# A change to a kernel

A Trainium2 kernel in raw Bass. Each change is traced through the code before it is run; then its result is given, and at the end why.

## The inputs

From the reference program:

~~~python
kernel_name = 'mk_perceiver_d2_seqx_r8_8c9abf'
~~~

The reference program's inputs, by name, type and shape:

~~~text
x: float32 [8, 32, 512]
ctx_4096: float32 [8, 512, 512]
L0_xattn_W_lin1: float32 [64, 256]
L0_xattn_b_lin1: float32 [64]
L0_xattn_W_lin2: float32 [64, 256]
L0_xattn_b_lin2: float32 [64]
L0_xattn_W_conv1: float32 [32, 64]
L0_xattn_W_conv2: float32 [64, 64]
L0_xattn_W_conv3: float32 [32, 128]
L0_attn_Wq: float32 [512, 4096]
L0_attn_bq: float32 [4096]
L0_attn_Wk: float32 [512, 4096]
L0_attn_bk: float32 [4096]
L0_attn_Wv: float32 [512, 4096]
L0_attn_bv: float32 [4096]
L0_attn_Wo: float32 [4096, 512]
L0_attn_bo: float32 [512]
L0_attn_gq: float32 [4096]
L0_attn_gk: float32 [4096]
L0_ffn_U1: float32 [512, 128]
L0_ffn_V1: float32 [128, 2752]
L0_ffn_U2: float32 [1376, 128]
L0_ffn_V2: float32 [128, 512]
L0_ffn_b1: float32 [2752]
L0_ffn_b2: float32 [512]
L1_xattn_Wq: float32 [512, 512]
L1_xattn_Wk: float32 [512, 128]
L1_xattn_Wv: float32 [512, 128]
L1_xattn_Wo: float32 [512, 512]
L1_attn_Lambda_ri: float32 [64, 2]
L1_attn_p_ri: float32 [64, 2]
L1_attn_q_ri: float32 [64, 2]
L1_attn_Vc_ri: float32 [64, 64, 2]
L1_attn_Ct_ri: float32 [1, 64, 2]
L1_attn_Bp: float32 [64, 1]
L1_attn_D: float32 [1]
L1_attn_log_step: float32 [1]
L1_ffn_w1: float32 [1792, 512]
L1_ffn_mean_w1: float32 [1792, 512]
L1_ffn_w2: float32 [512, 1792]
L1_ffn_mean_w2: float32 [512, 1792]
L1_ffn_w3: float32 [1792, 512]
L1_ffn_mean_w3: float32 [1792, 512]
~~~

## The kernel

This version passes the check below. Parts that the changes do not touch are left out, as marked.

~~~python
from contextlib import ExitStack
import numpy as np
import concourse.bass as bass
from concourse import mybir
F32 = mybir.dt.float32
F16 = mybir.dt.float16
BF16 = mybir.dt.bfloat16
I32 = mybir.dt.int32
ALU = mybir.AluOpType
ACT = mybir.ActivationFunctionType
AX = mybir.AxisListType
P = 128
B, C, N = 8, 32, 512
ROWS = B * C
RT = ROWS // P
KC = N // P
QB = P // C
METHODS = 4
WIN = 10
NUM_BITS = 10
CONSTANTS = ("ident", "iota", "headmask", "rowsof", "mask", "mask0", "times", "kvmask")
class Steps:
    def __init__(self, eng, sem, base=0):
        self.eng, self.sem, self.base, self.n = eng, sem, base, 0
    def __call__(self, ins):
        self.n += 1
        ins.then_inc(self.sem, 1)
        self.eng.wait_ge(self.sem, self.base + self.n)
# ... lines 29 to 48 left out
    def sb(self, name, shape, dt=F32):
        return self.stack.enter_context(self.nc.sbuf_tensor(f"{self.name}_{name}", shape, dt))
    def ps(self, name, shape):
        bank = self.stack.enter_context(self.nc.psum_tensor(f"{self.name}_{name}", [P, N], F32))
        seen = bank[0:shape[0], 0:int(np.prod(shape[1:]))]
        if len(shape) == 3:
            return seen.rearrange("p (a b) -> p a b", b=shape[2])
        if len(shape) == 4:
            return seen.rearrange("p (a b c) -> p a b c", b=shape[2], c=shape[3])
        return seen
    def sem(self, name):
        handle = self.nc.alloc_semaphore(f"{self.name}_{name}")
        USED.append(handle)
        return handle
def phase_setup(nc, T, D):
    with Scope(nc, "setup") as s:
        loaded = s.sem("loaded")
        with nc.Block() as block:
            @block.sync
            def _(sp):
                sp.dma_start(T["x"][:], D["x"].rearrange("b c n -> (b c) n").rearrange("(t p) n -> p t n", p=P)).then_inc(loaded, 16)
                for name in CONSTANTS:
                    sp.dma_start(T[name][:], D[name]).then_inc(loaded, 16)
                sp.wait_ge(loaded, 16 * (1 + len(CONSTANTS)))
            @block.vector
            def _(dve):
                nc.vector.memset(T["ones"][:], 1.0)
def phase_layernorm(nc, T, name, early=None):
    with Scope(nc, name) as s:
        stats = s.sb("stats", [P, RT, 6])
        mv = s.sb("mv", [P, RT, 2])
        std = s.sb("std", [P, RT])
        var = s.sb("var", [P, RT])
        rstd = s.sb("rstd", [P, RT])
        room = s.sb("room", [P, RT])
        turned = [s.ps(f"turned{t}", [P, KC * P]) for t in range(RT)]
        step, var_ready, std_ready, xn_ready, turn_ready = (s.sem(n) for n in ("step", "var", "std", "xn", "turn"))
        with nc.Block() as block:
            @block.sync
            def _(sp):
                if early:
                    early(sp)
# ... lines 91 to 106 left out
            def _(act):
                act.wait_ge(var_ready, 1)
                nc.scalar.activation(std[:], var[:], ACT.Sqrt).then_inc(std_ready, 1)
                act.wait_ge(turn_ready, 2)
                nc.scalar.copy(T["xnT"][:, :, P:2 * P], turned[1][:].rearrange("p (c r) -> p c r", c=KC))
            @block.tensor
            def _(pe):
                for t in range(RT):
                    pe.wait_ge(xn_ready, t + 1)
                    for c in range(KC):
                        last = nc.tensor.transpose(turned[t][:, c * P:(c + 1) * P], T["xn"][:, t, c * P:(c + 1) * P], T["ident"][:])
                    last.then_inc(turn_ready, 1)
class ContextKV:
    def __init__(self, nc, s, D):
        self.nc, self.D = nc, D
# ... lines 122 to 127 left out
        self.weights_in, self.made, self.copied = s.sem("kvw"), s.sem("kvmade"), s.sem("kvcopied")
# ... lines 129 to 131 left out
        D = self.D
# ... lines 133 to 182 left out
def phase_sort(nc, T, D):
    with Scope(nc, "sort") as s:
        rows = s.sb("rows", [C, N])
        pts = s.sb("pts", [P, 3 * B, KC])
        loaded = s.sem("loaded")
# ... lines 188 to 192 left out
        low = s.sb("low", [C, 2])
        high = s.sb("high", [C, 2])
# ... lines 195 to 200 left out
        S = s.sb("S", [P, 3, METHODS, BT], I32)
# ... lines 202 to 208 left out
        HALF = METHODS // 2 * BT
# ... lines 210 to 213 left out
        one = s.sb("one", [P, 1], BF16)
        order = s.sb("order", [P, METHODS * B, KC])
        ties = s.sb("ties", [P, METHODS * B, KC])
        earlier = s.sb("earlier", [P, KC, N])
# ... lines 218 to 220 left out
        (step, low_ready, low_out, low_in, key_ready, keyT_ready, turned, keys_out, lstep, earlier_ready) = (
            s.sem(n) for n in ("step", "low", "lowout", "lowin", "key", "keyT", "turned", "keysout", "lstep", "earlier"))
# ... lines 223 to 237 left out
            def _(sp):
                def late_keys(sp):
                    move_keys(sp, 1)
                context.move(sp, late_keys)
            @block.gpsimd
            def _(pool):
                go = Steps(pool, lstep)
                go(nc.gpsimd.memset(earlier[:], 1.0))
                go(nc.gpsimd.memset(later[:], 1.0))
                go(nc.gpsimd.affine_select(out=earlier[:], in_=earlier[:], compare_op=ALU.is_gt, fill=0.0, base=0,
                                           pattern=[[P, KC], [-1, N]], channel_multiplier=1))
                go(nc.gpsimd.affine_select(out=later[:], in_=later[:], compare_op=ALU.is_gt, fill=0.0, base=0,
                                           pattern=[[-P, KC], [1, N]], channel_multiplier=-1))
                nc.gpsimd.tensor_tensor(earlier[:], earlier[:], later[:], ALU.subtract).then_inc(earlier_ready, 1)
# ... lines 252 to 394 left out
BLK = 12
SUBS = 2
SUB = BLK // SUBS
SPAN = SUB + WIN - 1
SROWS = SUB * WIN
STEP = 64
MROWS = (SUBS - 1) * STEP + SROWS
PAIRBLK = 2
SB = PAIRBLK * BLK
PAD = WIN // 2
BLOCKS = -(-N // BLK)
SBS = -(-BLOCKS // PAIRBLK)
NP = BLOCKS * BLK
EXT = 528
HEADS = 4
# ... lines 410 to 416 left out
            def _(pe):
                for t in range(RT):
                    for c in range(KC):
                        last = nc.tensor.transpose(turned[t][:, c * P:(c + 1) * P], T[src][:, t, c * P:(c + 1) * P], T["ident"][:])
                    last.then_inc(turn_ready, 1)
            @block.vector
            def _(dve):
                dve.wait_ge(turn_ready, 1)
                nc.vector.tensor_copy(T[dst][:, :, 0:P], turned[0][:].rearrange("p (c r) -> p c r", c=KC))
            @block.scalar
            def _(act):
                act.wait_ge(turn_ready, 2)
                nc.scalar.copy(T[dst][:, :, P:2 * P], turned[1][:].rearrange("p (c r) -> p c r", c=KC))
def phase_order(nc, T, D, src, srcT, W, name, load_weights):
    with Scope(nc, name) as s:
# ... lines 432 to 434 left out
        own = [s.sb(f"own{u}", [P, 3, KC, C], BF16) for u in range(2)]
# ... lines 436 to 441 left out
        ext, F4 = W["ext"], W["F4"]
        MT = METHODS * KC
        with nc.Block() as block:
            @block.sync
            def _(sp):
                sp.dma_start(feat_d.rearrange("(t p n) -> p t n", p=P, n=N), T[src][:]).then_inc(feat_out, 16)
                sp.wait_ge(feat_out, 16)
                for m in range(METHODS):
                    sp.dma_start(F4[m * C:(m + 1) * C, :, 0:N], feat_d.rearrange("(b c n) -> c b n", c=C, n=N)).then_inc(feat_in, 16)
                load_weights(sp)
                sp.wait_ge(feat_in, 16 * METHODS)
# ... lines 453 to 479 left out
            def _(dve):
                vec = nc.vector
                with dve.Fori(0, B // 2) as pair:
                    for u in range(2):
                        b = pair * 2 + u
                        for t in range(KC):
                            for m in range(METHODS):
                                i = t * METHODS + m
                                dve.wait_ge(place_used, pair * (2 * MT) + (u * MT + i + 1))
                                vec.tensor_scalar(place[i % RING][:], W["iota"][:],
                                                  T["rank"][:, bass.ds((b * KC) + (m * B * KC + t), 1)], None,
                                                  ALU.is_equal).then_inc(place_ready, 1)
            @block.tensor
            def _(pe):
                pe.sem_inc(place_used, RING)
                with pe.Fori(0, B // 2) as pair:
                    for u in range(2):
                        pe.wait_ge(own_ready, pair * 2 + (u + 1))
                        pe.wait_ge(order_out, pair * 2 + (u + 1))
                        for t in range(KC):
                            for m in range(METHODS):
                                i = t * METHODS + m
                                pe.wait_ge(place_ready, pair * (2 * MT) + (u * MT + i + 1))
# ... lines 503 to 508 left out
            def _(act):
                act.sem_inc(order_out, 2)
                for t in range(RT):
                    for k in range(3):
# ... lines 513 to 515 left out
                        nc.scalar.copy(piece[t][:, k], before).then_inc(piece_ready, 1)
                with act.Fori(0, B // 2) as pair:
                    for u in range(2):
                        act.wait_ge(place_used, pair * (2 * MT) + (RING + (u + 1) * MT))
                        nc.scalar.copy(ext[:, bass.ds(pair * 2 + u, 1), PAD:PAD + N],
                                       ordered[u][:].unsqueeze(1)).then_inc(order_out, 1)
class WindowWeights:
    def __init__(self, s, D, which, O):
        self.D, self.which, self.O = D, which, O
        self.lin = s.sb("lin", [64, 256])
        self.convT = s.sb("convT", [64, O])
        self.bl = s.sb("bl", [64, 1])
        self.loaded = s.sem("loaded")
    def load(self, sp):
        D, which = self.D, self.which
# ... lines 531 to 542 stand in the diff
    tail = EXT - N
# ... lines 544 to 576 stand in the diff
                    for c in range(CHUNKS):
                        size = P if c < KC else tail
                        at = slice(c * P, c * P + size)
                        if i >= 2:
                            pe.wait_ge(v_copied, i - 1)
                        for r in range(QB):
                            per = QB // banks
                            mm = nc.tensor.matmul(vp[i % 2][r // per][0:size, r % per].rearrange("p h o -> p (h o)"),
# ... lines 585 to 634 stand in the diff
                    size = P if i % CHUNKS < KC else tail
                    per = QB // banks
                    act.wait_ge(v_made, i + 1)
# ... lines 638 to 644 stand in the diff
            def _(sp):
                for q in range(HALVES):
                    for c in range(CHUNKS):
# ... lines 648 to 657 stand in the diff
                    sp.wait_ge(written[u], len(range(u, HALVES * CHUNKS, 3)) * 16)
TB = HALVES * SBS
VPART = 4
VPARTS = -(-SBS // VPART)
VRING = 2
GROUP = 2
GROUPS = -(-SBS // GROUP)
SCORE_LAG, SUM_LAG, TURN_LAG = 1, 2, 3
def phase_window_attention(nc, T, D, W, O, name):
    G = O // C
    NG = B * O // P
    K = HEADS * SPAN
    HC = QB * HEADS
    ext, F4 = W["ext"], W["F4"]
# ... lines 672 to 674 left out
    with Scope(nc, name) as s:
        diff = [s.sb(f"diff{u}", [P, QB, SB, WIN], F16) for u in range(2)]
        centred = [s.sb(f"centred{u}", [MROWS, PAIRBLK * HC, SPAN]) for u in range(2)]
        prob = [s.sb(f"prob{u}", [MROWS, PAIRBLK * HC, SPAN]) for u in range(3)]
        pnorm = [s.sb(f"pnorm{u}", [MROWS, PAIRBLK * QB, STEP]) for u in range(2)]
        top = [s.sb(f"top{u}", [MROWS, PAIRBLK * HC]) for u in range(2)]
# ... lines 681 to 689 stand in the diff
        mv = s.sb("mv", [P, NG, 2])
        var = s.sb("var", [P, NG])
# ... lines 692 to 708 stand in the diff
                    if 0 <= t - lag < TB:
                        body(t - lag)
# ... lines 711 to 721 stand in the diff
                        before = part - VRING
                        sp.wait_ge(out_ready, min((before // VPARTS) * SBS + (before % VPARTS + 1) * VPART,
                                                  (before // VPARTS + 1) * SBS))
                    at = (q * EXT + k0 * SB) * row
                    for a in range(2):
# ... lines 727 to 738 stand in the diff
                    q, k, u, size = g // SBS, g % SBS, g % 2, blocks_of(g) * BLK
                    if g >= 2:
                        pool.wait_ge(score_ready, g - 1)
                    bs = slice(q * QB, (q + 1) * QB)
                    e = ext[:, bs, k * SB:k * SB + size]
                    spread = bass.AP(e.tensor, e.offset, [list(x) for x in e.ap] + [[1, WIN]])
                    f = F4[:, bs, k * SB:k * SB + size]
                    ins = nc.gpsimd.tensor_tensor(diff[u][:, :, 0:size], spread, f.unsqueeze(3).to_broadcast([P, QB, size, WIN]),
                                                  ALU.subtract)
                    if k == 0:
                        go = Steps(pool, pstep, q * 2 * PAD)
                        for n in range(PAD):
# ... lines 751 to 754 left out
                            centre = F4[:, bs, n:n + 1]
                            go(nc.gpsimd.tensor_tensor(diff[u][:, :, n, 0:w], e0, centre.to_broadcast([P, QB, w]), ALU.subtract))
                            ins = nc.gpsimd.tensor_tensor(diff[u][:, :, n, w:WIN], last.to_broadcast([P, QB, WIN - w]),
                                                          centre.to_broadcast([P, QB, WIN - w]), ALU.subtract)
                    ins.then_inc(diff_ready, 1)
                def normalise(g):
# ... lines 761 to 764 left out
                    nc.gpsimd.tensor_tensor(pnorm[g % 2][:, 0:n, 0:K].rearrange("p r (h w) -> p r h w", w=SPAN),
                                            prob[g % 3][:, 0:n * HEADS].rearrange("p (r h) w -> p r h w", h=HEADS),
                                            inv[g % 2][:, 0:n * HEADS].rearrange("p (r h) -> p r h", h=HEADS).unsqueeze(3)
                                            .to_broadcast([MROWS, n, HEADS, SPAN]), ALU.mult).then_inc(norm_done, 1)
# ... lines 769 to 778 left out
            def _(pe):
                def scores(g):
                    q, k, u = g // SBS, g % SBS, g % 2
                    if k == 0:
                        pe.wait_ge(high_ready, q + 1)
                        pe.wait_ge(low_ready, q + 1)
# ... lines 785 to 790 left out
                    for blk in range(n):
                        for r in range(QB):
                            for part, last in ((hi, False), (lo, True)):
                                for b in range(SUBS):
                                    sub = blk * BLK + b * SUB
                                    at = k * SB + sub
# ... lines 797 to 801 left out
                def turn(g):
# ... lines 803 to 806 left out
                    for x in range(blocks_of(g) * 2):
                        mm = nc.tensor.transpose(probP[u][:, x, :], pnorm[u][:, 2 * x:2 * x + 2].rearrange("p r w -> p (r w)"),
                                                 T["ident"][0:MROWS, 0:MROWS])
                    mm.then_inc(turned, 1)
# ... lines 811 to 837 stand in the diff
            def _(act):
                def exponent(g):
                    n = blocks_of(g) * HC
                    act.wait_ge(sub_done, g + 1)
# ... lines 842 to 844 left out
                def bring(g):
# ... lines 846 to 849 left out
                    nc.scalar.copy(probT[u][:, 0:n * MROWS], probP[u][:, 0:n].rearrange("p x m -> p (x m)")).then_inc(copied, 1)
                def second_half(g):
# ... lines 852 to 855 left out
                    at = slice(QB, 2 * QB)
                    if i % 2 == 0:
                        ins = nc.scalar.mul(hi[1][:, :, h, :], ext[:, at, :], T["headmask"][:, h:h + 1])
                        if h == HEADS - 1:
                            ins.then_inc(high_ready, 1)
                    else:
                        ins = nc.scalar.mul(lo[1][:, :, h, :], W["lo"][:, at, :], T["headmask"][:, h:h + 1])
                        if h == HEADS - 1:
                            ins.then_inc(low_ready, 1)
                for h in range(HEADS // 2):
                    ins = nc.scalar.mul(hi[0][:, :, h, :], ext[:, 0:QB, :], T["headmask"][:, h:h + 1])
                ins.then_inc(high_ready, 1)
# ... lines 868 to 871 left out
            def _(dve):
# ... lines 873 to 894 left out
                def inverse(g):
                    n = blocks_of(g) * HC
                    dve.wait_ge(sum_done, g + 1)
# ... lines 898 to 900 left out
                def take(g):
# ... lines 902 to 905 left out
                    points = min((k + 1) * SB, N) - n0
                    dve.wait_ge(out_ready, g + 1)
                    for grp in range(G):
                        made = outP[(q * GROUPS + group) % 2][grp][:, 0:points * WIN]
                        vec.bn_stats(stats[:, q * G + grp, group, :], made)
                        ins = vec.tensor_reduce(best[:, q * G + grp, n0:n0 + points], made.rearrange("p (n i) -> p n i", i=WIN),
                                                AX.X, ALU.max)
                    ins.then_inc(taken, 1)
                for h in range(HEADS // 2, HEADS):
                    vec.tensor_scalar(hi[0][:, :, h, :], ext[:, 0:QB, :], T["headmask"][:, h:h + 1], None, ALU.mult)
                for h in range(HEADS):
                    ins = vec.tensor_scalar(lo[0][:, :, h, :], W["lo"][:, 0:QB, :], T["headmask"][:, h:h + 1], None, ALU.mult)
                ins.then_inc(low_ready, 1)
                ticks((SUM_LAG, sums), (SCORE_LAG, top_of), (SUM_LAG, inverse), (SCORE_LAG, shift), (TURN_LAG + 1, take))
                dve.wait_ge(taken, HALVES * GROUPS)
                tail = s.sem("tail")
                go = Steps(dve, tail)
                for g in range(NG):
                    go(vec.bn_aggr(mv[:, g, :], stats[:, g].rearrange("p c k -> p (c k)")))
                vec.tensor_scalar(var[:], mv[:, :, 1], 1e-5, None, ALU.add).then_inc(var_ready, 1)
# ... lines 926 to 933 stand in the diff
    with Scope(nc, "conv3") as s:
        w = s.sb("w", [P, 4, P])
        acc = [s.ps(f"acc{t}", [P, N]) for t in range(RT)]
        stats = s.sb("stats", [P, RT, 6])
        mv = s.sb("mv", [P, RT, 2])
        var, std, rstd, room = (s.sb(n, [P, RT]) for n in ("var", "std", "rstd", "room"))
        y = s.sb("y", [P, RT, N])
        z = s.sb("z", [P, RT, N])
        loaded, made, var_ready, std_ready, step = (s.sem(n) for n in ("loaded", "made", "var", "std", "step"))
        with nc.Block() as block:
            @block.vector
            def _(dve):
                vec = nc.vector
                go = Steps(dve, step)
                for t in range(RT):
                    dve.wait_ge(made, t + 1)
                    go(vec.bn_stats(stats[:, t, :], acc[t][:]))
                    go(vec.bn_aggr(mv[:, t, :], stats[:, t, :]))
                vec.tensor_scalar(var[:], mv[:, :, 1], 1e-5, None, ALU.add).then_inc(var_ready, 1)
                dve.wait_ge(std_ready, 1)
# ... lines 954 to 961 left out
            def _(act):
                act.wait_ge(var_ready, 1)
                nc.scalar.activation(std[:], var[:], ACT.Sqrt).then_inc(std_ready, 1)
            @block.sync
            def _(sp):
                sp.dma_start(w[:], D["conv3"].rearrange("p (k o) -> p k o", o=P)).then_inc(loaded, 16)
            @block.tensor
            def _(pe):
                pe.wait_ge(loaded, 16)
                for t in range(RT):
                    nc.tensor.matmul(acc[t][:], w[:, 0], T["xn"][:, t, :], start=True, stop=False)
                    nc.tensor.matmul(acc[t][:], w[:, 1], f1[:, t, :], start=False, stop=False)
                    nc.tensor.matmul(acc[t][:], w[:, 2], f2[:, 2 * t, :], start=False, stop=False)
                    nc.tensor.matmul(acc[t][:], w[:, 3], f2[:, 2 * t + 1, :], start=False, stop=True).then_inc(made, 1)
QH, HD = 32, 128
# ... lines 977 to 988 left out
        loaded, qk_made, v_made, qk_used, v_used, squared, summed, cleared = (
            s.sem(n) for n in ("loaded", "qk", "v", "qkused", "vused", "squared", "summed", "clear"))
# ... lines 991 to 1005 left out
                def _(sp):
                    with sp.Fori(0, QH // 2 - 1) as j:
                        for u in range(2):
                            sp.wait_ge(v_made, j * 2 + (u + 1))
                            load(sp, j * 2 + (u + 2), u)
# ... lines 1011 to 1033 left out
                def _(pool):
                    nc.gpsimd.memset(attT[:], 0.0)
# ... lines 1036 to 1072 left out
            std = ph.sb("std", [P, RT, 1 + C])
            inv = ph.sb("inv", [P, RT, 1 + C])
            room = ph.sb("room", [P, RT, 1 + C])
            top = ph.sb("top", [P, RT * QH])
# ... lines 1077 to 1140 left out
                def _(pool):
                    for i in range(4):
                        place(pool, nc.gpsimd.tensor_copy, i, SHARES[0])
                @block.scalar
                def _(act):
                    act.wait_ge(rms_ready, 1)
                    nc.scalar.activation(std[:], rms[:], ACT.Sqrt).then_inc(root_ready, 1)
                    for i in range(5):
                        if i < 4:
                            act.wait_ge(centred, i + 1)
                            a = att[:, i * HH:(i + 1) * HH, :]
                            nc.scalar.activation(a, a, ACT.Exp).then_inc(exp_done, 1)
                        if i >= 1:
                            place(act, nc.scalar.copy, i - 1, SHARES[1])
# ... lines 1155 to 1166 left out
                def _(sp):
                    sp.dma_start(bo[:], bass.AP(D["bo"].tensor, 0, [[0, P], [1, N]])).then_inc(bo_in, 16)
                    for u in range(4):
                        sp.dma_start(wo[u][:], D["Wo"][u * P:(u + 1) * P, :]).then_inc(wo_in[u], 16)
                    kernel.load(sp)
                    with sp.Fori(0, QH // 4 - 1) as j:
                        for u in range(4):
                            sp.wait_ge(wo_used, j * 4 + (u + 1))
                            sp.dma_start(wo[u][:], D["Wo"][bass.ds(j * (4 * P) + (u + 4) * P, P), :]).then_inc(wo_in[u], 16)
                    kernel.store(sp)
# ... lines 1177 to 1199 left out
                def _(act):
                    kernel.step_size(act)
# ... lines 1202 to 1217 left out
FF, RANK = 1376, 128
FCH = -(-FF // P)
# ... lines 1220 to 1232 left out
        loaded, p_made, p_taken, g_made, g_act, hid_ready, z_used, z_taken, o_made, step = (
            s.sem(n) for n in ("loaded", "pm", "pt", "gm", "ga", "hid", "zu", "zt", "om", "step"))
        size = [min(P, FF - j * P) for j in range(FCH)]
# ... lines 1236 to 1274 left out
            def _(act):
                act.wait_ge(loaded, 16 * 6)
                for j in range(FCH):
                    act.wait_ge(g_made, j + 1)
                    if j >= 2:
                        act.wait_ge(hid_ready, j - 1)
                    nc.scalar.activation(act_g[j % 2][0:size[j], :], gP[j % 2][0:size[j], 0, :], ACT.Silu,
                                         bias=b1[0:size[j], 0, j:j + 1]).then_inc(g_act, 1)
# ... lines 1283 to 1301 left out
KVH, XD = 8, 16
# ... lines 1303 to 1306 left out
PART = WN // B
class BinaryWeights:
    def __init__(self, nc, keep, D):
        self.nc, self.D = nc, D
# ... lines 1311 to 1315 left out
        self.size = s.sb("size", [P, PART], BF16)
# ... lines 1317 to 1319 left out
        cols = bass.ds(b * PART, PART)
# ... lines 1321 to 1339 left out
        ins = self.nc.scalar.activation(self.sign[:, i, bass.ds(b * PART, PART)], self.raw[u][:, i, :], ACT.Sign)
# ... lines 1341 to 1352 left out
        probT = [s.sb(f"probT{u}", [P, N]) for u in range(2)]
# ... lines 1354 to 1362 left out
            s.sem(n) for n in ("loaded", "qm", "qt", "qb", "score", "top", "exp", "turned", "tt",
                               "mixed", "inv", "outs", "ot", "otk", "final"))
# ... lines 1365 to 1380 left out
            def _(sp):
                with sp.Fori(0, B // 2 - 1) as j:
                    for u in range(2):
                        sp.wait_ge(mixed, j * (2 * KVH) + (u + 1) * KVH)
                        load(sp, j * 2 + (u + 2), u)
                        weights.load_again(sp, j * 2 + (u + 2), u)
                weights.loaded(sp)
# ... lines 1388 to 1533 left out
        self.nc, self.D = nc, D
        self.g0 = room[:, 0:2 * N].rearrange("p (a n) -> p a n", n=N)
        self.cols = s.sb("cols", [P, 14])
# ... lines 1537 to 1553 left out
        D = self.D
        def spread(name, n):
            return bass.AP(D[name].tensor, 0, [[0, P], [1, n]])
        for dst, src in ((self.g0[:].rearrange("p a n -> p (a n)"), spread("s4g0", 2 * N)), (self.cols[:], D["s4cols"]),
                         (self.pcol[:], D["s4p"]), (self.vc[:], D["s4vc"]), (self.bp[:], D["s4bp"]), (self.cT[:], D["s4c"]),
                         (self.ft[:], D["s4ft"]), (self.lstep[:], spread("s4step", 1))):
# ... lines 1560 to 1587 left out
        vec = self.nc.vector
        go = Steps(dve, self.go_s)
        mul, add, sub = ALU.mult, ALU.add, ALU.subtract
# ... lines 1591 to 1606 left out
        go(vec.scalar_tensor_tensor(out=self.v8[:, 0, :], in0=self.vri[:, 1, :], scalar=nupper, in1=self.prod[:, 0, :], op0=mul, op1=add))
        go(vec.tensor_scalar(self.prod[:, 1, :], self.vri[:, 1, :], lower, None, mul))
        vec.scalar_tensor_tensor(out=self.v8[:, 1, :], in0=self.vri[:, 0, :], scalar=upper, in1=self.prod[:, 1, :], op0=mul, op1=add
                                 ).then_inc(self.v8_ready, 1)
# ... lines 1611 to 1620 left out
        go(vec.scalar_tensor_tensor(out=self.tmp[:], in0=self.di[:], scalar=nupper, in1=self.tmp[:], op0=mul, op1=add))
# ... lines 1622 to 1649 left out
        at = self.c4[0][:], self.c4[1][:]
# ... lines 1651 to 1658 left out
        loaded = s.sem("loaded")
# ... lines 1660 to 1667 left out
            def _(pe):
                pe.wait_ge(loaded, 32)
                for t in range(RT):
                    for c in range(KC):
                        mm = nc.tensor.matmul(yP[t][:], T["xnT"][:, c, t * P:(t + 1) * P], toep[:, c, :], start=(c == 0), stop=(c == KC - 1))
                    mm.then_inc(y_made, 1)
            @block.vector
            def _(dve):
                vec = nc.vector
                go = Steps(dve, go_s)
                dve.wait_ge(loaded, 32)
                for t in range(RT):
                    go(vec.scalar_tensor_tensor(out=T["x"][:, t, :], in0=T["xn"][:, t, :], scalar=dvec[:], in1=T["x"][:, t, :],
                                                op0=ALU.mult, op1=ALU.add))
                for t in range(RT):
                    dve.wait_ge(y_made, t + 1)
                    y = yP[t]
                    back = bass.AP(y.tensor, y.offset + N - 1, [list(y.ap[0]), [-1, N]])
                    go(vec.tensor_tensor(T["x"][:, t, :], back, T["x"][:, t, :], ALU.add))
def phase_binary_ffn(nc, T, weights):
    with Scope(nc, "ffn1") as s:
# ... lines 1689 to 1692 left out
        sumP = s.ps("sum", [P, 3])
        gP = [s.ps(f"gp{u}", [P, 2, ROWS]) for u in range(2)]
        oP = [s.ps(f"op{t}", [P, N]) for t in range(RT)]
        total_ready, sum_made, mean_ready, w_ready, g_made, g_act, hid_ready, o_used, step = (
            s.sem(n) for n in ("tot", "sm", "mr", "wr", "gm", "ga", "hid", "ou", "step"))
# ... lines 1698 to 1701 left out
        with nc.Block() as block:
            @block.scalar
            def _(act):
                for j in range(FIC):
                    act.wait_ge(g_made, j + 1)
                    if j >= 2:
                        act.wait_ge(hid_ready, j - 1)
                    nc.scalar.activation(act_g[j % 2][:], gP[j % 2][:, 0, :], ACT.Silu).then_inc(g_act, 1)
# ... lines 1710 to 1731 left out
            def _(dve):
# ... lines 1733 to 1745 left out
                for j in range(FIC):
# ... lines 1747 to 1751 left out
                    vec.tensor_tensor(hid[j % 2][:], gP[j % 2][:, 1, :], act_g[j % 2][:], ALU.mult).then_inc(hid_ready, 1)
# ... lines 1753 to 1756 left out
def phase_points(nc, T, D):
    with Scope(nc, "points") as s:
# ... lines 1759 to 1762 left out
        with Scope(nc, "win") as w:
            W = {"ext": w.sb("ext", [P, B, EXT]), "F4": w.sb("F4", [P, B, NP]), "iota": T["iota"]}
            for stage, (O, src, srcT, new) in enumerate(((C, "xn", "xnT", f1), (2 * C, "f1", "f1T", f2))):
                with Scope(nc, f"stage{stage}") as v:
                    if stage:
                        T["f1"] = f1
# ... lines 1769 to 1774 stand in the diff
                        phase_order(nc, T, D, src, srcT, W, f"order{stage}", weights.load)
                        phase_window_weights(nc, T, D, W, stage, O, weights, f"weights{stage}")
                    phase_window_attention(nc, T, D, W, O, f"attend{stage}")
        phase_conv3(nc, T, D, f1, f2)
# ... lines 1779 to 1781 left out
        T = {
            "x": s.sb("x", [P, RT, N]),
            "xn": s.sb("xn", [P, RT, N]),
            "xnT": s.sb("xnT", [P, KC, ROWS]),
            "ident": s.sb("ident", [P, P]),
            "ones": s.sb("ones", [P, P]),
            "iota": s.sb("iota", [P, N], F16),
            "headmask": s.sb("headmask", [P, HEADS]),
# ... lines 1790 to 1810 left out
                def _(sp):
                    sp.dma_start(D["out"].rearrange("b c n -> (b c) n").rearrange("(t p) n -> p t n", p=P), T["x"][:]).then_inc(stored, 16)
                    sp.wait_ge(stored, 16)
def window_constants():
    ok = np.zeros((2, PAIRBLK, SUBS, SUB, SPAN), bool)
    rows = np.zeros((P, P), np.float32)
# ... lines 1817 to 1836 left out
def kernel(**inputs):
    import ml_dtypes
    import numpy as _np
    import concourse.bacc as _bacc
    from concourse import mybir as _mybir
    from concourse.bass_utils import run_bass_kernel_spmd as _run
    a = {k: _np.asarray(v) for k, v in inputs.items()}
# ... lines 1844 to 1852 stand in the diff
    heads = (_np.arange(P)[:, None] % C // 8 == _np.arange(HEADS)).astype(_np.float32)
    g0, cc, ft = state_space_constants()
    half = _np.zeros((P, 4), _np.float32)
    half[:NS, 0], half[NS:, 1], half[NS:, 2] = 1, 1, -1
    def two(v):
        return _np.tile(v, (2, 1))
    arrays = {
        "x": a["x"],
        "ctx_4096": ctx,
        "pts": ctx[:, :3, :].reshape(8, 3, 4, 128).transpose(3, 1, 0, 2).reshape(128, 96),
        "ident": _np.eye(P, dtype=_np.float32),
        "iota": _np.broadcast_to(_np.arange(N), (P, N)).astype(_np.float16),
        "headmask": heads,
# ... lines 1866 to 1872 stand in the diff
        "convT0": a["L0_xattn_W_conv1"].T, "convT1": a["L0_xattn_W_conv2"].T,
        "conv3": conv3.reshape(P, 4 * P),
        "Wq": a["L0_attn_Wq"], "Wk": a["L0_attn_Wk"], "Wv": a["L0_attn_Wv"], "Wo": a["L0_attn_Wo"], "bo": a["L0_attn_bo"],
# ... lines 1876 to 1888 left out
        "s4vc": _np.tile(a["L1_attn_Vc_ri"].transpose(1, 2, 0), (1, 1, 2)),
        "s4bp": a["L1_attn_Bp"], "s4D": a["L1_attn_D"], "s4step": a["L1_attn_log_step"],
        **{f"f{k or 'w'}": _np.stack([a[f"L1_ffn_{k + '_' * bool(k)}{n}"].T.reshape(-1, P, w).transpose(1, 0, 2).reshape(P, WN)
                                      for n, w in (("w1", FI), ("w3", FI), ("w2", N))], axis=1) for k in ("", "mean")},
# ... lines 1893 to 1899 stand in the diff
    for name, v in arrays.items():
        sent[f"in_{name}_dram"] = _np.ascontiguousarray(v)
        D[name] = nc.dram_tensor(f"in_{name}_dram", v.shape, _mybir.dt.from_np(v.dtype), kind="ExternalInput").ap()
    for name, n in scratch.items():
        D[name] = nc.dram_tensor(name, [n], _mybir.dt.float32, kind="Internal").ap()
# ... lines 1905 to 1908 left out
~~~

## The check

Each version is built for the chip and then run in the instruction-level simulator with its race detector on. The run must end, and the outputs must be finite and agree with the reference within bounds. A version can fail by a data race, a semaphore race, a deadlock, NaN or inf, wrong values, a read of memory that it has not written, or a refusal by the build. The simulator fills memory that was never written with NaN and refuses most reads of bytes that still belong to an earlier tile. The race detector takes semaphore waits and drains, with what follows from them, as order. Queue order serves between TensorE's matmuls and transposes, except in the row-tile case below; on another engine it does not order a compute instruction's write after an earlier compute instruction's read, whatever the distance. It also counts as data races, when nothing orders them, two engines on one PSUM bank and 32-partition quadrant, reads included; two matmuls from different row tiles of one tiling mode into one bank and quadrant; and two Pool instructions in which different Q7 cores both read or both write the same 16 partitions, the cores being counted from each operand's start partition. A wait on an engine's compute instruction covers its earlier compute instructions. Most reads of SBUF or PSUM bytes last written under another tensor's name are refused, padding included.

## Change 1, to the kernel above

~~~diff
--- before.py
+++ after.py
@@ -531,12 +531,10 @@
         sp.dma_start(self.lin[:], D[f"lin{which}"]).then_inc(self.loaded, 16)
         sp.dma_start(self.convT[:], D[f"convT{which}"]).then_inc(self.loaded, 16)
         sp.dma_start(self.bl[:], D[f"blin{which}"].rearrange("(p o) -> p o", o=1)).then_inc(self.loaded, 16)
-PARTS = HEADS + 1
 CHUNKS = KC + 1
 HALVES = B // QB
 def value_rows(D, O):
-    row = PARTS * QB * O
-    return D["scratch_values"].tensor, row
+    return D["scratch_values"].tensor, HEADS * QB * O
 def phase_window_weights(nc, T, D, W, which, O, L, name):
     perm = PERM[which]
     ext, F4 = W["ext"], W["F4"]
@@ -544,33 +542,36 @@
     banks = HEADS * O * QB // N
     with Scope(nc, name) as s:
         lin, convT, bl = L.lin, L.convT, L.bl
-        blb = s.sb("blb", [64, P])
-        bias = s.sb("bias", [P, O])
-        wc = s.sb("wc", [P, O])
-        wdn = s.sb("wdn", [P, O])
         wd = s.sb("wd", [P, HEADS, O])
-        F16c = s.sb("F16c", [P, B, N], F16)
-        FR = s.sb("FR", [P, B, N])
+        F16c = s.sb("F16c", [P, KC, N], F16)
         high = s.sb("high", [P, B, EXT], F16)
-        stage = [s.sb(f"stage{u}", [P, PARTS, QB, O]) for u in range(3)]
-        wp = s.ps("wp", [P, 3 * O])
+        stage = [s.sb(f"stage{u}", [P, HEADS, QB, O]) for u in range(3)]
+        wp = s.ps("wp", [P, 2 * O + 1])
+        FX, WX = W["FX"], W["WX"]
+        pairs = F4.rearrange("p (j s) n -> p s j n", s=2) if O == C else F4.rearrange("p (q s a) n -> p s q a n", s=2, a=2)
+        FXs = FX if O == C else FX.rearrange("p (q a) n -> p q a n", a=2)
+        F16s = F16c if O == C else F16c.rearrange("p (q a) n -> p q a n", a=2)
         vp = [[s.ps(f"vp{u}{i}", [P, QB // banks, HEADS, O]) for i in range(banks)] for u in range(2)]
-        cp = [s.ps(f"cp{u}", [P, QB, O]) for u in range(2)]
-        spread, made, split, v_made, v_copied, own_made, own_copied, rounded, step, cleared = (
-            s.sem(n) for n in ("spread", "made", "split", "vmade", "vcopied", "ownmade", "owncopied", "rounded", "step", "cleared"))
+        made, split, v_made, v_copied, cleared, step = (
+            s.sem(n) for n in ("made", "split", "vmade", "vcopied", "cleared", "step"))
         written = [s.sem(f"written{u}") for u in range(3)]
         values, row = value_rows(D, O)
         with nc.Block() as block:
             @block.tensor
             def _(pe):
                 pe.wait_ge(L.loaded, 16 * 3)
-                for half in range(2):
+                def columns(half, m):
+                    at = half * (METHODS * C) + perm.index(m)
+                    return lin[:, at:at + METHODS * (C - 1) + 1:METHODS]
+                for m in range(METHODS):
+                    nc.tensor.matmul(wp[m * C:(m + 1) * C, 0:O], columns(1, m), convT[:], start=True, stop=True)
+                for strip in range(QB):
                     for m in range(METHODS):
-                        at = half * (METHODS * C) + perm.index(m)
-                        nc.tensor.matmul(wp[m * C:(m + 1) * C, half * O:(half + 1) * O],
-                                         lin[:, at:at + METHODS * (C - 1) + 1:METHODS], convT[:], start=True, stop=True)
-                pe.wait_ge(spread, 1)
-                nc.tensor.matmul(wp[:, 2 * O:3 * O], blb[:], convT[:], start=True, stop=True).then_inc(made, 1)
+                        nc.tensor.matmul(wp[strip * C:(strip + 1) * C, O:2 * O], columns(strip % 2, m), convT[:],
+                                         start=(m == 0), stop=(m == METHODS - 1))
+                for at in range(0, P, O):
+                    mm = nc.tensor.matmul(wp[at:at + O, 2 * O:2 * O + 1], convT[:], bl[:], start=True, stop=True)
+                mm.then_inc(made, 1)
                 pe.wait_ge(split, 1)
                 i = 0
                 for q in range(HALVES):
@@ -585,50 +586,34 @@
                                                   ext[:, q * QB + r, at], wd[:].rearrange("p h o -> p (h o)"), start=True, stop=True)
                         mm.then_inc(v_made, 1)
                         i += 1
-                        if c == KC:
-                            continue
-                        n = q * KC + c
-                        pe.wait_ge(rounded, q + 1)
-                        if n >= 2:
-                            pe.wait_ge(own_copied, n - 1)
-                        for r in range(QB):
-                            nc.tensor.matmul(cp[n % 2][:, r], FR[:, q * QB + r, at], wc[:], start=True, stop=False)
-                            mm = nc.tensor.matmul(cp[n % 2][:, r], F4[:, q * QB + r, at], wdn[:], start=False, stop=True)
-                        mm.then_inc(own_made, 1)
             @block.vector
             def _(dve):
                 vec = nc.vector
                 go = Steps(dve, step)
-                dve.wait_ge(L.loaded, 16 * 3)
-                vec.tensor_copy(blb[:], bl[:].to_broadcast([64, P])).then_inc(spread, 1)
                 dve.wait_ge(made, 1)
-                go(vec.tensor_copy(bias[:], wp[:, 2 * O:3 * O]))
-                go(vec.tensor_copy(wc[:], wp[:, 0:O]))
-                go(vec.tensor_scalar(wdn[:], wp[:, O:2 * O], -1.0, None, ALU.mult))
                 for h in range(HEADS):
-                    ins = vec.tensor_scalar(wd[:, h, :], wp[:, O:2 * O], T["headmask"][:, h:h + 1], None, ALU.mult)
+                    ins = vec.tensor_scalar(wd[:, h, :], wp[:, 0:O], T["headmask"][:, h:h + 1], None, ALU.mult)
                 ins.then_inc(split, 1)
-                def round_own(q):
-                    bs = slice(q * QB, (q + 1) * QB)
-                    go(vec.tensor_copy(F16c[:, bs], F4[:, bs, 0:N]))
-                    vec.tensor_copy(FR[:, bs], F16c[:, bs]).then_inc(rounded, 1)
-                def take_own(q):
-                    for c in range(KC):
-                        n, i = q * KC + c, q * CHUNKS + c
-                        dve.wait_ge(own_made, n + 1)
-                        if i >= 3:
-                            dve.wait_ge(written[i % 3], i // 3 * 16)
-                        vec.tensor_tensor(stage[i % 3][:, HEADS], cp[n % 2][:], bias[:].unsqueeze(1).to_broadcast([P, QB, O]), ALU.add
-                                          ).then_inc(own_copied, 1)
-                    i = q * CHUNKS + KC
-                    dve.wait_ge(written[i % 3], i // 3 * 16)
-                    vec.memset(stage[i % 3][0:tail, HEADS], 0.0).then_inc(cleared, 1)
-                round_own(0)
-                round_own(1)
-                take_own(0)
+                dve.wait_ge(cleared, 1)
+                for s2 in range(2):
+                    centre = slice(s2 * 2 * C, s2 * 2 * C + C)
+                    less = slice(s2 * 2 * C + C, (s2 + 1) * 2 * C)
+                    vec.tensor_copy(WX[centre, s2 * O:(s2 + 1) * O], wp[centre, O:2 * O])
+                    vec.tensor_scalar(WX[less, s2 * O:(s2 + 1) * O], wp[less, O:2 * O], -1.0, None, ALU.mult)
+                vec.tensor_copy(W["bias"][:], wp[:, 2 * O:2 * O + 1])
+                for s2 in range(2):
+                    centre = slice(s2 * 2 * C, s2 * 2 * C + C)
+                    go(vec.tensor_copy(F16s[centre, ..., 0:N], pairs[centre, s2, ..., 0:N]))
+                    vec.tensor_copy(FXs[centre, ..., 0:N], F16s[centre, ..., 0:N])
                 go(vec.tensor_copy(high[:], ext[:]))
                 vec.tensor_tensor(W["lo"][:], ext[:], high[:], ALU.subtract)
-                take_own(1)
+            @block.gpsimd
+            def _(pool):
+                nc.gpsimd.memset(WX[:], 0.0).then_inc(cleared, 1)
+                for s2 in range(2):
+                    less = slice(s2 * 2 * C + C, (s2 + 1) * 2 * C)
+                    nc.gpsimd.tensor_copy(FXs[less, ..., 0:N], pairs[less, s2, ..., 0:N])
+                nc.gpsimd.memset(FX[:, :, N:NP], 0.0)
             @block.scalar
             def _(act):
                 for i in range(HALVES * CHUNKS):
@@ -638,7 +623,7 @@
                     if i >= 3:
                         act.wait_ge(written[i % 3], i // 3 * 16)
                     for k in range(banks):
-                        ins = nc.scalar.copy(stage[i % 3][0:size, 0:HEADS, k * per:(k + 1) * per, :].rearrange("p h r o -> p r h o"),
+                        ins = nc.scalar.copy(stage[i % 3][0:size, :, k * per:(k + 1) * per, :].rearrange("p h r o -> p r h o"),
                                              vp[i % 2][k][0:size])
                     ins.then_inc(v_copied, 1)
             @block.sync
@@ -648,10 +633,6 @@
                         i = q * CHUNKS + c
                         size = P if c < KC else tail
                         sp.wait_ge(v_copied, i + 1)
-                        if c < KC:
-                            sp.wait_ge(own_copied, q * KC + c + 1)
-                        else:
-                            sp.wait_ge(cleared, q + 1)
                         sp.dma_start(bass.AP(values, (q * EXT + c * P) * row, [[row, size], [1, row]]),
                                      stage[i % 3][0:size].rearrange("p h r o -> p (h r o)")).then_inc(written[i % 3], 16)
                 for u in range(3):
@@ -681,9 +662,7 @@
         total = [s.sb(f"total{u}", [MROWS, PAIRBLK * HC]) for u in range(2)]
         inv = [s.sb(f"inv{u}", [MROWS, PAIRBLK * HC]) for u in range(2)]
         probT = [s.sb(f"probT{u}", [P, PAIRBLK * 2 * MROWS]) for u in range(2)]
-        vT = [s.sb(f"vT{u}", [P, VPART * PAIRBLK * SUBS, 2, 2 * O]) for u in range(VRING)]
-        own = [s.sb(f"own{u}", [SB, VPART, QB * O]) for u in range(VRING)]
-        own_hot = s.sb("ownhot", [SB, SB * WIN])
+        vT = [s.sb(f"vT{u}", [P, VPART * PAIRBLK * SUBS, 2, P // 2 if G == 1 else O]) for u in range(VRING)]
         hi = [s.sb(f"hi{q}", [P, QB, HEADS, EXT], F16) for q in range(HALVES)]
         lo = [s.sb(f"lo{q}", [P, QB, HEADS, EXT], F16) for q in range(HALVES)]
         stats = s.sb("stats", [P, NG, GROUPS, 6])
@@ -692,17 +671,20 @@
         std = s.sb("std", [P, NG])
         rstd = s.sb("rstd", [P, NG])
         room = s.sb("room", [P, NG])
+        middle = s.sb("middle", [P, NG])
+        moved = s.sb("moved", [P, NG])
+        FX, WX, bias = W["FX"], W["WX"], W["bias"]
         best = W["new"]
         scoreP = [s.ps(f"score{u}", [P, PAIRBLK, QB, HEADS * SPAN]) for u in range(2)]
         probP = [s.ps(f"prob_t{u}", [P, PAIRBLK * 2, MROWS]) for u in range(2)]
         outP = [[s.ps(f"outp{u}{grp}", [P, GROUP * SB * WIN]) for grp in range(G)] for u in range(2)]
         (diff_ready, score_ready, sub_done, exp_done, inv_done, norm_done, turned, copied, out_ready, taken,
-         top_done, sum_done, pstep, var_ready, std_ready, mult_done, hot_in, high_ready, low_ready, cleared) = (
+         top_done, sum_done, pstep, var_ready, std_ready, mult_done, high_ready, low_ready, cleared) = (
             s.sem(n) for n in ("diff", "score", "sub", "exp", "inv", "norm", "turned", "copied", "outr", "taken",
-                               "top", "sum", "pstep", "var", "std", "mult", "hotin", "high", "low", "cleared"))
+                               "top", "sum", "pstep", "var", "std", "mult", "high", "low", "cleared"))
         values_in = [s.sem(f"valuesin{u}") for u in range(VRING)]
         values, row = value_rows(D, O)
-        PER_PART = (4 * HEADS + 1) * 16
+        PER_PART = 4 * HEADS * 16
         def ticks(*turns):
             for t in range(TB + TURN_LAG + 1):
                 for lag, body in turns:
@@ -711,11 +693,9 @@
         with nc.Block() as block:
             @block.sync
             def _(sp):
-                sp.dma_start(own_hot[:], D["ownhot"]).then_inc(hot_in, 16)
                 for part in range(HALVES * VPARTS):
                     q, k0, u = part // VPARTS, part % VPARTS * VPART, part % VRING
-                    blocks = min(VPART * PAIRBLK, BLOCKS - k0 * PAIRBLK)
-                    sbs, subs = -(-blocks // PAIRBLK), blocks * SUBS
+                    subs = min(VPART * PAIRBLK, BLOCKS - k0 * PAIRBLK) * SUBS
                     if part < VRING:
                         sp.wait_ge(cleared, part + 1)
                     else:
@@ -727,12 +707,10 @@
                         for h in range(HEADS):
                             rows = slice(a * STEP + h * SPAN, a * STEP + (h + 1) * SPAN)
                             for pair in range(2):
-                                sp.dma_start(vT[u][rows, 0:subs, pair, a * O:(a + 1) * O],
+                                col = a * O if G == 1 else 0
+                                sp.dma_start(vT[u][rows, 0:subs, pair, col:col + O],
                                              bass.AP(values, at + (h * QB + pair * 2 + a) * O, [[row, SPAN], [SUB * row, subs], [1, O]])
                                              ).then_inc(values_in[u], 16)
-                    sp.dma_start(own[u][:, 0:sbs, :],
-                                 bass.AP(values, at + HEADS * QB * O, [[row, SB], [SB * row, sbs], [1, QB * O]])
-                                 ).then_inc(values_in[u], 16)
             @block.gpsimd
             def _(pool):
                 def windows_minus_centre(g):
@@ -811,27 +789,33 @@
                 def weigh(g):
                     q, k, u, n = g // SBS, g % SBS, g % 2, blocks_of(g)
                     part = q * VPARTS + k // VPART
-                    if g == 0:
-                        pe.wait_ge(hot_in, 16)
                     if k % VPART == 0:
                         pe.wait_ge(values_in[part % VRING], (part // VRING + 1) * PER_PART)
                     group, c = q * GROUPS + k // GROUP, k % GROUP * SB * WIN
                     if c == 0 and group >= 2:
                         pe.wait_ge(taken, group - 1)
                     made = outP[group % 2]
-                    for grp in range(G):
-                        nc.tensor.matmul(made[grp][:, c:c + n * BLK * WIN], own[part % VRING][0:n * BLK, k % VPART, grp * P:(grp + 1) * P],
-                                         own_hot[0:n * BLK, 0:n * BLK * WIN], start=True, stop=False, skip_group_check=True)
+                    for x in range(2):
+                        points = FX[:, q * 2 + x, k * SB:k * SB + n * BLK]
+                        dst, w = (made[0][x * 2 * O:(x + 1) * 2 * O], WX) if G == 1 else (made[x], WX)
+                        nc.tensor.matmul(dst[:, c:c + n * BLK * WIN], w[:], points.unsqueeze(2).to_broadcast([P, n * BLK, WIN]),
+                                         start=True, stop=False, skip_group_check=True)
                     pe.wait_ge(copied, g + 1)
                     for blk in range(n):
                         for b in range(SUBS):
                             sub = blk * SUBS + b
+                            cols = slice(c + sub * SROWS, c + (sub + 1) * SROWS)
+                            x = k % VPART * PAIRBLK * SUBS + sub
                             for pair in range(2):
-                                grp, at = (pair, 0) if G == 2 else (0, pair * 2 * O)
-                                mm = nc.tensor.matmul(made[grp][at:at + 2 * O, c + sub * SROWS:c + (sub + 1) * SROWS],
-                                                      vT[part % VRING][:, k % VPART * PAIRBLK * SUBS + sub, pair, :],
-                                                      probT[u][:, (blk * 2 + pair) * MROWS + b * STEP:(blk * 2 + pair) * MROWS + b * STEP + SROWS],
-                                                      start=False, stop=True, skip_group_check=True)
+                                y = (blk * 2 + pair) * MROWS + b * STEP
+                                if G == 1:
+                                    mm = nc.tensor.matmul(made[0][pair * 2 * O:(pair + 1) * 2 * O, cols], vT[part % VRING][:, x, pair, :],
+                                                          probT[u][:, y:y + SROWS], start=False, stop=True, skip_group_check=True)
+                                    continue
+                                for a in range(2):
+                                    rows = slice(a * STEP, (a + 1) * STEP)
+                                    mm = nc.tensor.matmul(made[a][pair * O:(pair + 1) * O, cols], vT[part % VRING][rows, x, pair, :],
+                                                          probT[u][rows, y:y + SROWS], start=False, stop=True, skip_group_check=True)
                     mm.then_inc(out_ready, 1)
                 ticks((TURN_LAG, turn), (SCORE_LAG, scores), (TURN_LAG, weigh))
             @block.scalar
@@ -926,8 +910,11 @@
                 dve.wait_ge(std_ready, 1)
                 go(vec.reciprocal(rstd[:], std[:]))
                 refine_rsqrt(vec, go, rstd[:], var[:], room[:])
+                go(vec.tensor_scalar(middle[:], mv[:, :, 0], bias[:], None, ALU.add))
+                go(vec.tensor_scalar(middle[:], middle[:], -1.0, bias[:], ALU.mult, ALU.add))
+                go(vec.tensor_tensor(moved[:], middle[:], rstd[:], ALU.mult))
                 for g in range(NG):
-                    go(vec.tensor_scalar(best[:, g, :], best[:, g, :], mv[:, g, 0:1], rstd[:, g:g + 1], ALU.subtract, ALU.mult))
+                    go(vec.tensor_scalar(best[:, g, :], best[:, g, :], rstd[:, g:g + 1], moved[:, g:g + 1], ALU.mult, ALU.add))
                     go(vec.scalar_tensor_tensor(out=best[:, g, :], in0=best[:, g, :], scalar=0.2, in1=best[:, g, :],
                                                 op0=ALU.mult, op1=ALU.max))
 def phase_conv3(nc, T, D, f1, f2):
@@ -1769,6 +1756,9 @@
                         T["f1T"] = T["xnT"]
                         phase_turn(nc, T, "f1", "f1T", "turnf1")
                     W["lo"] = v.sb("lo", [P, B, EXT], F16)
+                    W["FX"] = v.sb("FX", [P, KC, NP])
+                    W["WX"] = v.sb("WX", [P, 2 * O])
+                    W["bias"] = v.sb("bias", [P, 1])
                     W["new"] = new
                     with Scope(nc, f"lin{stage}") as l:
                         weights = WindowWeights(l, D, stage, O)
@@ -1844,9 +1834,9 @@
     conv3T = a["L0_xattn_W_conv3"].T
     conv3 = _np.zeros((P, 4, P), _np.float32)
     for r in range(QB):
-        d, h = slice(r * C, (r + 1) * C), (r % 2) * 2 * C
+        d, h = slice(r * C, (r + 1) * C), (r // 2) * 2 * C
         conv3[d, 0, d], conv3[d, 1, d] = conv3T[0:C], conv3T[C:2 * C]
-        conv3[h:h + 2 * C, 2 + r // 2, d] = conv3T[2 * C:4 * C]
+        conv3[h:h + 2 * C, 2 + r % 2, d] = conv3T[2 * C:4 * C]
     ctx = a["ctx_4096"]
     bf = ml_dtypes.bfloat16
     masks, rows_of, times = window_constants()
@@ -1866,7 +1856,6 @@
         "mask": masks[0].astype(bf),
         "mask0": masks[1].astype(bf),
         "times": times,
-        "ownhot": _np.repeat(_np.eye(SB, dtype=_np.float32), WIN, axis=1),
         "rowsof": rows_of.astype(bf),
         "lin0": a["L0_xattn_W_lin1"], "lin1": a["L0_xattn_W_lin2"],
         "blin0": a["L0_xattn_b_lin1"], "blin1": a["L0_xattn_b_lin2"],
@@ -1893,7 +1882,7 @@
     }
     scratch = {"scratch_low": 48, "scratch_keys": METHODS * B * N, "scratch_order0": ROWS * N, "scratch_order1": ROWS * N,
                "scratch_kernel": 2 * N, "scratch_kT": B * P * N, "scratch_v": B * P * N,
-               "scratch_values": HALVES * EXT * PARTS * QB * 2 * C}
+               "scratch_values": HALVES * EXT * HEADS * QB * 2 * C}
     nc = _bacc.Bacc("TRN2", target_bir_lowering=False, num_devices=1)
     D = {}
     sent = {}
~~~

### Trace

1. The hunks in order.
- Constants: `PARTS` goes; `row` becomes `HEADS * QB * O`.
- Weights allocations: `blb, bias, wc, wdn, FR, cp` go; `F16c` is `[P, KC, N]`; `wp` is `[P, 2*O+1]`; new views `pairs, FXs, F16s`.
- TensorE: three groups into `wp`; the `cp` matmuls go.
- VectorE: writes `WX`, `W["bias"]`, centre rows of `FX`.
- New GpSimd block: `WX` memset with `cleared`, less rows of `FX`, tail memset.
- ScalarE and Sync: `stage` without the fifth part; waits on `own_copied`, `cleared` go.
- Attention: `vT` last dim 64; `own`, `own_hot`, `hot_in` go; `PER_PART` 256; `middle`, `moved` new.
- `weigh`: `WX` x `FX` opens the groups; row-split matmuls for G = 2.
- Normalisation tail rewritten; `FX, WX, bias` allocated per stage; `conv3` permuted; scratch smaller.

2. Numbers. QB = 4, KC = 4, HALVES = 2, BLOCKS = 43, NP = 516, SBS = 22, STEP = 64, MROWS = 124, SPAN = 15, K = 60. Stage 0: O = 32, G = 1, NG = 2. Stage 1: O = 64, G = 2, NG = 4.

3. TensorE groups in `wp`. All operands (`lin`, `convT`, `bl`) start at partition 0 with 64 rows, so one row tile. Group one writes columns 0:O, quadrant m. Group two writes columns O:2O, quadrant `strip`, four accumulating matmuls in a row, `start` on m = 0. Do the later `start=True` matmuls spoil it? The Trainium skill, "PSUM — Partial Sum Buffer", states that a first matmul clears bits, not data, over the bank on the written quadrants. Each strip group is finished before the next start on its quadrant, so the data stays. Group three writes column 2O at partitions 0, 32, 64, 96 (O = 32) or 0, 64 (O = 64). `made` sits on the last matmul and VectorE waits `made >= 1` before any read of the bank. The `L.loaded` wait of VectorE went, and VectorE no longer reads `bl`.

4. `WX`. Pool writes it whole, then `cleared` = 1; `dve.wait_ge(cleared, 1)` precedes the VectorE writes. These are disjoint: s2 = 0 rows 0:32 and 32:64, columns 0:O; s2 = 1 rows 64:96 and 96:128, columns O:2O. Each reads PSUM as its only input. The remaining blocks keep the zeros. TensorE reads `WX` only in the next block.

5. VectorE on `F16c` and `FX`. `go(tensor_copy(F16s[centre]...))` waits on `step` before the copy into `FXs[centre]`. Trip s2 = 1 writes rows 64:96 of `F16c` while trip 0 read rows 0:32, so no write follows a read of the same bytes. Shapes for O = 64: `pairs[centre, s2]` is [32, 2, 2, 512], matching `F16s` [32, q 2, a 2, 512]. Batch index is q*4 + s*2 + a, slot q*2 + a.

6. The new Pool block, neighbour by neighbour. Four instructions: A `memset(WX)`, B `tensor_copy(FXs[32:64], pairs[32:64, 0])`, C the same on rows 96:128, D `memset(FX[:, :, N:NP])`. Only A increments a semaphore and the block holds no wait at all; the passing Pool block in `phase_sort` wraps each step in `go`. In bytes, B, C and D are disjoint: different rows, or columns 0:512 against 512:516. The check adds a further rule: two Pool instructions race when different Q7 cores both read or both write the same 16 partitions, cores counted from each operand's start partition.
- A: output starts at 0, so core k writes partitions 16k to 16k+15; partitions 32:48 belong to core 2, 48:64 to core 3.
- B: output starts at 32, so core 0 writes 32:48 and core 1 writes 48:64.
- C: output starts at 96, so core 0 writes 96:112 and core 1 writes 112:128; A gives these to cores 6 and 7.
- D: starts at 0 again, cores 2, 3 on 32:64 and cores 6, 7 on 96:128.
So A and B write partitions 32:48 from cores 2 and 0; B and D do so within the same tensor `FX`; C and D likewise from cores 0 and 6. Does anything order them? `cleared` is waited on by VectorE only; Pool never waits. The Trainium skill, "GPSIMD Engine Reference", warns that consecutive Pool instructions are no barrier between cores: a core starts the next instruction when its own share is done. The rule as worded names partitions, not bytes, so the disjoint columns do not close it. This is a data race on every schedule, in `weights0`.

7. Removed waits. Sync dropped `own_copied` and `cleared`; VectorE no longer writes `stage`. `sp.wait_ge(v_copied, i + 1)` covers the only writer, and ScalarE keeps `written[i % 3] >= i // 3 * 16`. Ten DMAs give slot counts 4, 3, 3, as the final wait expects.

8. `values_in`. Per part 2 x 4 x 2 = 16 DMAs, 256, equal to `PER_PART`. Scratch: 2 x 528 x 16 x 64 covers row = 1024 at O = 64. Last part: k0 = 20, subs = 6, last point 480 + 5*6 + 14 = 524, below 528. For G = 2 both a write columns 0:64, on rows 0:60 and 64:124, disjoint. Rows 60:64 and 124:128 depend on the clearing of `vT`, whose lines are left out.

9. `weigh`, opening matmuls. G = 1: `WX` is [128, 64], output rows x*64:(x+1)*64; slot q*2 + x holds batches 2j + s, row block x*64 + s*32, which is batch r = 2x + s, as `pair*2 + a` in `vT`. Last trip k = 21, n = 1: columns 504:516, inside NP, with 512:516 written by D. A second `start=True` at c = 240 clears bits of the bank after the group at c = 0 has finished; its own columns are then set and accumulated. The moving operand has step 0 over WIN, 240 columns; whether the builder accepts that broadcast, the Trainium skill does not say.

10. G = 2. Row tile a = 0 (rows 0:64) writes bank `made[0]`, a = 1 (rows 64:128) writes `made[1]`: different banks, so the row-tile rule is met. The opening matmul uses the full 128 rows, another tiling mode. Bank a, rows pair*64 hold batch pair*2 + a, matching `FX` slot a and column block s. In `conv3`, batch r is read from `2 + r % 2` at rows `(r // 2) * 64`: consistent.

11. Tail. `middle` = mean + bias, then -(mean + bias) + bias = -mean up to rounding; `best*rstd + moved` equals (best - mean)*rstd. The bias cancels, as it does under a per-row normalisation. Each step is under `go`. The sums: centre rows use `columns(0, m)` summed over m on rounded features, less rows the negated `columns(1, m)` sum; this equals the old contraction because `F4` repeats the features over the four methods.

12. Weighing. Arithmetic, counts and PSUM use close. A build refusal of the broadcast moving operand or of the `...` indexing is possible but not shown by any printed line. The unordered Pool writes of step 6 occur on every schedule, early in stage 0. The forecast is a data race among the Pool instructions in `phase_window_weights`.

Verdict before the run: it fails with a data race (chance of passing: 17 in 100).

### Result

The version failed with a data race.

~~~text
RaceCondition: Serialization hazard (Pool instruction with Q7 core 2 writing SBUF partitions 32-47 then Pool instruction with Q7 core 0 writing SBUF partitions 32-47): the earlier instruction is Pool instruction #26 and engine Pool is only synchronized with Pool instructions through #25 when the current instruction issues; two Q7 cores both reading, or both writing, the same 16 SBUF partitions at the same time can corrupt data and hang the Pool engine (seen on trn2 hardware). Make the Pool engine wait for the earlier instruction's completion before it issues the current one.
Earlier instruction:
I-2897 :  PL Memset out=[dt.float32@stage0_WX_set:[[64, 128], [1, 64]]] mode=Const constant=0  update:S[weights0_cleared]++1
Current instruction:
I-2898 :  PL TensorCopy out=[dt.float32@stage0_FX_set+66048:[[2064, 32], [516, 4], [1, 512]]] in=[dt.float32@win_F4_set+132096:[[4128, 32], [1032, 4], [1, 512]]] 
~~~

## Trying a fix

Step 6 found this fault: I-2897 is its `memset(WX)`, core 2 on partitions 32-47, and I-2898 is its B, core 0 there. The wait for #26 is missing; B and C also each race with the tail memset. Every Pool instruction of this block needs a completion wait.

~~~diff
--- before.py
+++ after.py
@@ -610,9 +610,10 @@
             @block.gpsimd
             def _(pool):
-                nc.gpsimd.memset(WX[:], 0.0).then_inc(cleared, 1)
+                go = Steps(pool, cleared)
+                go(nc.gpsimd.memset(WX[:], 0.0))
                 for s2 in range(2):
                     less = slice(s2 * 2 * C + C, (s2 + 1) * 2 * C)
-                    nc.gpsimd.tensor_copy(FXs[less, ..., 0:N], pairs[less, s2, ..., 0:N])
-                nc.gpsimd.memset(FX[:, :, N:NP], 0.0)
+                    go(nc.gpsimd.tensor_copy(FXs[less, ..., 0:N], pairs[less, s2, ..., 0:N]))
+                go(nc.gpsimd.memset(FX[:, :, N:NP], 0.0))
             @block.scalar
             def _(act):
~~~

`Steps` makes Pool wait for 1, 2, 3 and 4 on `cleared`, so each instruction completes before the next issues. VectorE still waits for 1; the later increments follow Pool's own wait for that counted one, so they are no semaphore race. No semaphore or space is added. The remaining risk is a fault in the attention phase, such as the row-split matmuls or the values, which this early race hid. Chance of passing: 80 in 100.

The patched version passed the check.

The run confirms that the reported pair and step 6's other pairs are ordered, and that no second fault showed; the patched version was not run on a chip. The waits on `cleared` cure the fault, but "Every Pool instruction of this block needs a completion wait" is too strong. Waits after the first memset and after C suffice. The wait after B gives up its overlap with C, and the one after the tail memset orders nothing in this block.

## Why change 1 failed

The deciding rule is the check's, and the message applies it: two unordered Pool instructions race when different Q7 cores both read or, as here, both write the same 16 partitions, the cores being counted from each operand's start partition; shared bytes are not needed. Before the change `phase_window_weights` had no Pool block. The Trainium skill, "GPSIMD Engine Reference", agrees that consecutive Pool instructions are no barrier between cores. Whether the cores meet on a chip depends on timing.

The trace in hindsight. Step 6 decided it, with its pair A and B. One side remark there is not exact: the Pool block in `phase_sort` does not wrap each step in `go`, since its last `tensor_tensor` only increments `earlier_ready`; the forecast does not rest on it. The further pairs of step 6 were not reported; the patched version orders them by waits. Its pass also settles step 12's doubts for the build and simulator: the broadcast moving operand and the `...` indexing are accepted. Step 8 left the clearing of `vT` to left-out lines; the patched version agrees with the reference within bounds.

To carry over. When a change adds GpSimd instructions whose operands start at different partitions, count the Q7 core for each 16-partition group from each operand's start. Where two different cores both read or both write the same group, check that Pool waits for the earlier instruction, directly or through another engine's waits, even if the tensors differ.
